# A change to a kernel

A Trainium2 kernel in raw Bass. Each change is traced through the code before it is run; then its result is given, and at the end why.

## The inputs

The reference program's inputs, by name, type and shape:

~~~text
x: float32 [64, 128, 256]
adj: int32 [64, 128, 128]
L0_gnn_ln1_g: float32 [256]
L0_gnn_ln1_b: float32 [256]
L0_gnn_ln2_g: float32 [256]
L0_gnn_ln2_b: float32 [256]
L0_gnn_wq: float32 [256, 256]
L0_gnn_bq: float32 [256]
L0_gnn_wk: float32 [256, 256]
L0_gnn_bk: float32 [256]
L0_gnn_wv: float32 [256, 256]
L0_gnn_bv: float32 [256]
L0_gnn_wo: float32 [256, 256]
L0_gnn_bo: float32 [256]
L0_gnn_w1: float32 [256, 1024]
L0_gnn_b1: float32 [1024]
L0_gnn_w2: float32 [1024, 256]
L0_gnn_b2: float32 [256]
L1_gnn_Wq: float32 [256, 256]
L1_gnn_Wk: float32 [256, 256]
L1_gnn_Wv: float32 [256, 256]
L1_gnn_Wo: float32 [256, 256]
L1_gnn_bo: float32 [256]
L1_gnn_gamma: float32 [256]
L1_gnn_beta: float32 [256]
~~~

## The kernel

This version passes the check below. Parts that the changes do not touch are left out, as marked.

~~~python
import concourse.bass as bass
from concourse import mybir
from contextlib import ExitStack
GRAPHS, NODES, D = 64, 128, 256
HEADS = 8
HD = D // HEADS
HIDDEN = 4 * D
PER = 4
GROUPS = GRAPHS // PER
TOK = PER * NODES
KT = D // 128
HT = HIDDEN // 128
HPT = 128 // HD
EPS = 1e-5
SCALE0 = 1.0 / float(HD) ** 0.5
SCALE1 = 1.0 / float(D) ** 0.5
MASKED = -1.0e30
CONSTS = 4
SPLIT = {n: i + 1 for i, n in enumerate(("wk", "wq", "wv", "wo", "w2", "w1", "qk1", "vo1"))}
ALL = slice(None)
LN_STEPS = 14
def build(nc, x, adj, ln1_g, ln1_b, ln2_g, ln2_b, wq, bq, wk, bk, wv, bv, wo, bo, w1, b1, w2, b2,
          wq1, wk1, wv1, wo1, bo1, gamma, beta, out):
    f32, f32r, i32 = mybir.dt.float32, mybir.dt.float32r, mybir.dt.int32
    ALU, ACT, AX = mybir.AluOpType, mybir.ActivationFunctionType, mybir.AxisListType
# ... lines 26 to 28 left out
    with ExitStack() as ctx:
        def sb(name, shape, dt=f32):
            return ctx.enter_context(nc.sbuf_tensor(name, shape, dt))
        def sem(name):
            return ctx.enter_context(nc.semaphore(name))
        def parts(name, shape):
            return sb(name + "_hi", shape, f32r), sb(name + "_lo", shape, f32r)
# ... lines 36 to 44 left out
        ident = sb("ident", [128, 128])
# ... lines 46 to 54 left out
        nx = sb("nx", [128, PER, D])
        qT = parts("qT", [128, KT, TOK])
        k_diag = parts("k_diag", [128, KT, HPT, TOK])
        v_one = sb("v_one", [128, PER, HEADS, HD + 1])
        p_s = sb("p_s", [128, 2, HEADS, NODES])
        neg_max = sb("neg_max", [128, 2, HEADS])
        pT = sb("pT", [128, 2, HEADS, NODES])
        rsum = sb("rsum", [128, 2, HEADS])
        attn = sb("attn", [128, 2, D])
        bv_cols = attn[:, 0, :].rearrange("p (t n) -> p t n", t=KT)
        attnT = parts("attnT", [128, 2, KT, NODES])
        x1 = sb("x1", [128, PER, D])
        n2T = parts("n2T", [128, KT, TOK])
        h_f = sb("h_f", [128, 2, TOK])
        hT = parts("hT", [128, HT, TOK])
        x2 = sb("x2", [128, PER, D])
        p1 = sb("p1", [128, PER, NODES])
        neg_max1 = sb("neg_max1", [128, PER])
        sum1 = sb("sum1", [128, PER])
        rsum1 = sb("rsum1", [128, PER])
        y = sb("y", [128, PER, D])
        x2T = [part[:, 0:KT, :] for part in hT]
        nxT = [part[:, KT:2 * KT, :] for part in hT]
        x2T_f = p_s[:, 0, :, :].rearrange("p h n -> p (h n)").rearrange("p (t n) -> p t n", t=KT)
        tT = p_s[:, 1, :, :].rearrange("p h n -> p (h n)").rearrange("p (t n) -> p t n", t=KT)
        vo = pT[:, 0, :, :].rearrange("p h n -> p (h n)").rearrange("p (b d) -> p b d", b=PER)
        p1T = pT[:, 1, 0:PER, :]
        raw = {"wk": x1[:, 0:KT, :], "wq": x1[:, KT:2 * KT, :]}
        raw["wv"], raw["wo"] = (h_f[:, i, :].rearrange("p (t n) -> p t n", t=KT) for i in range(2))
        raw["w1"] = pT[:, :, :, :].rearrange("p a h n -> p (a h n)").rearrange("p (t n) -> p t n", t=KT)
        raw["w2"] = p_s[:, :, :, :].rearrange("p a h n -> p (a h n)").rearrange("p (t n) -> p t n", t=HT)
        raw["wq1"], raw["wk1"] = x2[:, 0:KT, :], x2[:, KT:2 * KT, :]
        raw["wv1"], raw["wo1"] = y[:, 0:KT, :], y[:, KT:2 * KT, :]
        l1_T = {"wq1": raw["wv"], "wk1": raw["wo"], "wv1": raw["wq1"]}
        lns = {n: dict(stats=sb(f"stats{n}", [128, PER, 6]), mv=sb(f"mv{n}", [128, PER, 2]),
                       ve=sb(f"ve{n}", [128, PER]), rstd=sb(f"rstd{n}", [128, PER]),
                       shift=sb(f"shift{n}", [128, PER])) for n in (1, 2, 3)}
        bank = [ctx.enter_context(nc.psum_tensor(f"bank{i}", [128, 512], f32)) for i in range(8)]
# ... lines 93 to 110 left out
        pe_x2T = sem("pe_x2T")
# ... lines 112 to 118 left out
        act_pT, act_attnT = sem("act_pT"), sem("act_attnT")
        act_n2T = sem("act_n2T")
        act_h = sem("act_h")
        act_x2T, act_t, act_vo = sem("act_x2T"), sem("act_t"), sem("act_vo")
# ... lines 123 to 126 left out
        dve_pT, dve_r, dve_attn = sem("dve_pT"), sem("dve_r"), sem("dve_attn")
        dve_x1 = sem("dve_x1")
        dve_attnT = sem("dve_attnT")
        dve_n2T = sem("dve_n2T")
        dve_h_hi, dve_h = sem("dve_h_hi"), sem("dve_h")
        dve_x2 = sem("dve_x2")
        dve_x2T_hi, dve_x2T = sem("dve_x2T_hi"), sem("dve_x2T")
# ... lines 134 to 136 left out
        dve_y = sem("dve_y")
# ... lines 138 to 155 left out
        def _(sp):
            def load_x(g):
                sp.wait_ge(ln_dve[1], LN_STEPS * g)
                sp.wait_ge(pool_xbo, g)
                sp.dma_start(xs[:, :, :], x_v[g]).then_inc(x_load, 16)
            def load_adj(g):
                sp.wait_ge(pool_bias, 4 * g)
                sp.dma_start(adj_i[:, :, :], adj_v[g]).then_inc(adj_load, 16)
            def load_weight(n, dst, src):
                sp.dma_start(dst, src.rearrange("(t p) n -> p t n", p=128)).then_inc(w_load[n], 16)
            def store(g):
                sp.wait_ge(pool_out, 2 * g + 2)
                sp.dma_start(out_v[g], y[:, :, :]).then_inc(out_store, 16)
# ... lines 169 to 186 left out
            for half, finished, count in ((0, pool_out, 2 * GROUPS), (1, dve_out, 2)):
                b = slice(2 * half, 2 * half + 2)
                sp.wait_ge(finished, count)
                sp.dma_start(out_v[GROUPS - 1][:, b], y[:, b, :]).then_inc(out_store, 16)
            sp.wait_ge(out_store, 16 * (GROUPS + 1))
        @block.tensor
        def _(pe):
            mm, tr = nc.tensor.matmul, nc.tensor.transpose
            def mm3(out, a, b, first=True, last=True):
                (a_hi, a_lo), (b_hi, b_lo) = a, b
                mm(out, a_hi, b_hi, start=first, stop=False)
                mm(out, a_hi, b_lo, start=False, stop=False)
                return mm(out, a_lo, b_hi, start=False, stop=last)
            def both(p, *index):
                return [part[index] for part in p]
            def shift_columns(dst, w, b, cols_out):
                for m in range(cols_out):
                    for t in range(KT):
                        last = mm(dst[:, m:m + 1], w[:, t, 128 * m:128 * m + 128], b[:, t:t + 1],
                                  start=(t == 0), stop=(t == KT - 1))
                return last
            def shifts_kq():
                pe.wait_ge(ln1_load, LN1_ALL)
                for i, n in enumerate(("wk", "wq")):
                    pe.wait_ge(w_load[n], 16)
                    last = shift_columns(bank[6][:, KT * i:KT * i + KT], raw[n], cols["ln1_b"], KT)
                last.then_inc(pe_shift, 1)
            def shift_v():
                pe.wait_ge(w_load["wv"], 16)
                shift_columns(bank[7][:, 0:KT], raw["wv"], cols["ln1_b"], KT).then_inc(pe_shift, 1)
            def shift_bo():
                pe.wait_ge(dve_shift, 6)
                pe.wait_ge(w_load["wo"], 16)
                for t in range(KT):
                    last = mm(bank[7][:, 0:D], bv_cols[:, t, :], raw["wo"][:, t, :], start=(t == 0), stop=(t == KT - 1))
                last.then_inc(pe_shift, 1)
            def shifts_up():
                pe.wait_ge(dve_shift, 3)
                pe.wait_ge(w_load["w1"], 16)
                pe.wait_ge(col_load, COLS_ALL)
                shift_columns(bank[6], raw["w1"], cols["ln2_b"], HT).then_inc(pe_shift, 1)
            def l1_transpose(i):
                pe.wait_ge(w_load["l1"], L1_ALL)
                pe.wait_ge(dve_shift, 8)
                if i == 2:
                    pe.wait_ge(dve_l1, 1)
                for c in range(KT):
                    for r in range(KT):
                        last = tr(bank[7 - i % 2][:, D * c + 128 * r:D * c + 128 * r + 128],
                                  raw[("wq1", "wk1", "wv1")[i]][:, r, 128 * c:128 * c + 128], ident[:, :])
                last.then_inc(pe_l1, 1)
            def l1_product(k):
                pe.wait_ge(dve_l1, 2 + k)
                n, rhs = (("wq1", l1_T["wk1"]), ("wv1", raw["wo1"]))[k]
                for m in range(KT):
                    for c in range(KT):
                        last = mm(bank[6 + k][:, D * m:D * m + D], l1_T[n][:, c, 128 * m:128 * m + 128],
                                  rhs[:, c, :], start=(c == 0), stop=(c == KT - 1))
                last.then_inc(pe_l1_mm, 1)
            def weights(step):
                if step == 1:
                    l1_transpose(0)
                    l1_transpose(1)
                if step == 2:
                    l1_product(0)
                    l1_transpose(2)
                if step == 3:
                    l1_product(1)
            def nodes(b):
                return slice(128 * b, 128 * b + 128)
            def norm_transpose(g):
                pe.wait_ge(ln_dve[1], LN_STEPS * g + LN_STEPS)
                pe.wait_ge(act_pT, 4 * g)
                pe.wait_ge(dve_pT, 4 * g)
                for t in range(KT):
                    for b in range(PER):
                        last = tr(bank[2 + t][:, nodes(b)], nx[:, b, 128 * t:128 * t + 128], ident[:, :])
                last.then_inc(pe_nxT, 1)
            def project_k(g, m):
                pe.wait_ge(dve_nxT, 2 * g + 2)
                for t in range(KT):
                    last = mm3(bank[2 + m][:, :], both(wk_p, ALL, t, nodes(m)), both(nxT, ALL, t),
                               t == 0, t == KT - 1)
                last.then_inc(pe_k, 1)
            def project_q(g):
                pe.wait_ge(dve_s, 4 * g)
                for m in range(KT):
                    for t in range(KT):
                        last = mm3(bank[m][:, :], both(wq_p, ALL, t, nodes(m)), both(nxT, ALL, t),
                                   t == 0, t == KT - 1)
                    last.then_inc(pe_q, 1)
            def project_v(g):
                pe.wait_ge(dve_attn, 4 * g)
                pe.wait_ge(dve_x1, 4 * g)
                for half in range(2):
                    for b in (2 * half, 2 * half + 1):
                        for t in range(KT):
                            last = mm3(bank[4 + half][:, D * (b % 2):D * (b % 2) + D],
                                       both(nxT, ALL, t, nodes(b)), both(wv_p, ALL, t), t == 0, t == KT - 1)
                    last.then_inc(pe_v, 1)
# ... lines 287 to 295 left out
            def p_transpose(g, b):
                if b > 0:
                    pe.wait_ge(act_pT, 4 * g + b)
                    pe.wait_ge(dve_pT, 4 * g + b)
                for h in range(HEADS):
                    if h % HPT == 0:
# ... lines 302 to 304 left out
            def attend(g, b):
                pe.wait_ge(act_pT, 4 * g + b + 1)
                pe.wait_ge(dve_pT, 4 * g + b + 1)
                pe.wait_ge(act_v, 2 * g + 2)
                pe.wait_ge(dve_attn, 4 * g + b)
# ... lines 310 to 313 left out
            def attn_transpose(g, b):
                pe.wait_ge(dve_attn, 4 * g + b + 1)
                pe.wait_ge(dve_x1, 4 * g + b)
                for t in range(KT):
                    last = tr(bank[5][:, nodes(t)], attn[:, b % 2, 128 * t:128 * t + 128], ident[:, :])
                last.then_inc(pe_attnT, 1)
            def out_project(g, b):
                pe.wait_ge(dve_attnT, 4 * g + b + 1)
                for t in range(KT):
                    last = mm3(bank[5][:, 0:D], both(attnT, ALL, b % 2, t), both(wo_p, ALL, t), t == 0, t == KT - 1)
                last.then_inc(pe_wo, 1)
            def n2_transpose(g):
                pe.wait_ge(ln_dve[2], LN_STEPS * g + LN_STEPS)
                pe.wait_ge(dve_y, 4 * g)
                for t in range(KT):
                    for b in range(PER):
                        last = tr(bank[6 + t][:, nodes(b)], nx[:, b, 128 * t:128 * t + 128], ident[:, :])
                last.then_inc(pe_n2T, 1)
            def mlp_up(g, j):
                if j == 0:
                    pe.wait_ge(dve_n2T, 2 * g + 2)
                elif j >= 2:
                    pe.wait_ge(act_h, HT * g + j - 1)
                for t in range(KT):
                    last = mm3(bank[6 + j % 2][:, :], both(w1_p, ALL, t, nodes(j)), both(n2T, ALL, t),
                               t == 0, t == KT - 1)
                last.then_inc(pe_up, 1)
            def mlp_down(g, b):
                if b < 2:
                    pe.wait_ge(act_h, HT * g + HT - 1 + b)
                else:
                    pe.wait_ge(dve_x2, 4 * g + b - 1)
                for j in range(HT):
                    if b == 0:
                        pe.wait_ge(dve_h, HT * g + j + 1)
                    last = mm3(bank[6 + b % 2][:, 0:D], both(hT, ALL, j, nodes(b)), both(w2_p, ALL, j),
                               j == 0, j == HT - 1)
                last.then_inc(pe_down, 1)
            def x2_transpose(g):
                pe.wait_ge(dve_x2, 4 * g + 4)
                for t in range(KT):
                    for b in range(PER):
                        last = tr(bank[6 + t][:, nodes(b)], x2[:, b, 128 * t:128 * t + 128], ident[:, :])
                last.then_inc(pe_x2T, 1)
            def t_project(g):
                pe.wait_ge(dve_x2T, 2 * g + 2)
                for m in range(KT):
                    for t in range(KT):
                        last = mm3(bank[6 + m][:, :], both(qk1_p, ALL, t, nodes(m)), both(x2T, ALL, t),
                                   t == 0, t == KT - 1)
                    last.then_inc(pe_t, 1)
            def scores1(g):
                pe.wait_ge(act_t, g + 1)
                pe.wait_ge(dve_t, g + 1)
                for b in range(PER):
                    for t in range(KT):
                        last = mm(bank[6][:, nodes(b)], tT[:, t, nodes(b)], x2T_f[:, t, nodes(b)],
                                  start=(t == 0), stop=(t == KT - 1))
                last.then_inc(pe_s1, 1)
            def vo_project(g, half):
                if half == 1:
                    pe.wait_ge(dve_s1, g + 1)
                for b in (2 * half, 2 * half + 1):
                    for t in range(KT):
                        last = mm3(bank[7 - half][:, D * (b % 2):D * (b % 2) + D], both(x2T, ALL, t, nodes(b)),
                                   both(vo1_p, ALL, t), t == 0, t == KT - 1)
                last.then_inc(pe_vo, 1)
            def p1_transpose(g):
                pe.wait_ge(act_p1, 4 * g + 4)
                for b in range(PER):
                    last = tr(bank[0][:, nodes(b)], p1[:, b, :], ident[:, :])
                last.then_inc(pe_p1T, 1)
            def attend1(g):
                pe.wait_ge(dve_p1T, g + 1)
                pe.wait_ge(act_vo, g + 1)
                pe.wait_ge(dve_vo, g + 1)
                for half in range(2):
                    for b in (2 * half, 2 * half + 1):
                        last = mm(bank[6 + half][:, 256 * (b % 2):256 * (b % 2) + 256], p1T[:, b, :], vo[:, b, :],
                                  start=True, stop=True)
                    last.then_inc(pe_av1, 1)
            def turn(gp, ga, gb):
                P, A, B = gp is not None, ga is not None, gb is not None
                if B:
                    for j in range(HT):
                        if A and j == HT - 1:
                            scores(ga, 0)
                        mlp_up(gb, j)
                for k in range(PER + 1):
                    if A and (k or not B) and k < PER:
                        scores(ga, k)
                    if A and k >= 1:
                        p_transpose(ga, k - 1)
                    if A and k >= 2:
                        attn_transpose(ga, k - 2)
                    if B and k < PER:
                        mlp_down(gb, k)
                    if B and k == PER:
                        x2_transpose(gb)
                    if A and not B:
                        weights(k)
                    if A and k >= 1:
                        attend(ga, k - 1)
                    if A and k >= 2:
                        out_project(ga, k - 2)
                if P:
                    norm_transpose(gp)
                if B:
                    t_project(gb)
                if A:
                    attn_transpose(ga, PER - 1)
                if P:
                    project_k(gp, 0)
                if B:
                    scores1(gb)
                if A:
                    out_project(ga, PER - 1)
                if B:
                    vo_project(gb, 0)
                    vo_project(gb, 1)
                    p1_transpose(gb)
                if P:
                    project_k(gp, 1)
                if B:
                    attend1(gb)
                if P:
                    project_q(gp)
                if A:
                    n2_transpose(ga)
                if P:
                    project_v(gp)
            shifts_kq()
            pe.wait_ge(consts, CONSTS)
            norm_transpose(0)
            shift_v()
            for m in range(KT):
                pe.wait_ge(dve_lo, SPLIT["wk"])
                project_k(0, m)
            pe.wait_ge(dve_lo, SPLIT["wq"])
            project_q(0)
            shift_bo()
            pe.wait_ge(dve_lo, SPLIT["wv"])
            project_v(0)
            shifts_up()
            turn(1, 0, None)
            turn(2, 1, 0)
            with pe.Fori(2, GROUPS - 1) as g:
                turn(g + 1, g, g - 1)
            turn(None, GROUPS - 1, GROUPS - 2)
            turn(None, None, GROUPS - 1)
        @block.scalar
        def _(act):
            run = nc.scalar.activation
            for loads, loaded in ((ln1_loads, ln1_load), (col_loads, col_load)):
                for dst, src in loads:
                    with nc.allow_non_contiguous_dma(reason="a bias vector onto partitions"):
                        act.dma_start(dst[:, :], src.rearrange("(t p) -> p t", p=128)).then_inc(loaded, 16)
            def identity(dst, src, **kw):
                return run(dst, src, ACT.Identity, **kw)
            def high(n, w, gain=None):
                act.wait_ge(w_load[n], 16)
                if gain is None:
                    last = run(w[0][:, :, :], raw[n], ACT.Copy)
                else:
                    for t in range(KT):
                        last = run(w[0][:, t, :], raw[n][:, t, :], ACT.Copy, scale=gain[:, t:t + 1])
                last.then_inc(act_hi, 1)
            def weights(step):
                if step == 0:
                    act.wait_ge(dve_lo, SPLIT["w1"])
                if step in (2, 3):
                    k = step - 2
                    w, scale = ((qk1_p, SCALE1), (vo1_p, 1.0))[k]
                    act.wait_ge(pe_l1_mm, 1 + k)
                    run(w[0][:, :, :], bank[6 + k][:, :].rearrange("p (m d) -> p m d", m=KT), ACT.Copy,
                        scale=scale).then_inc(act_hi, 1)
            def nxT_copy(g):
                act.wait_ge(pe_nxT, g + 1)
                for t in range(KT):
                    identity(nxT[0][:, t, :], bank[2 + t][:, :]).then_inc(act_nxT, 1)
            def k_copy(g, m):
                act.wait_ge(pe_k, 2 * g + m + 1)
                if m == 0:
                    act.wait_ge(pe_s, 4 * g)
                for r in range(HPT):
                    s = slice(HD * r, HD * r + HD)
                    run(k_diag[0][s, m, r, :], bank[2 + m][s, :], ACT.Identity, bias=cols["bk"][s, m:m + 1]).then_inc(act_k, 1)
            def q_copy(g):
                for t in range(KT):
                    act.wait_ge(pe_q, 2 * g + t + 1)
                    run(qT[0][:, t, :], bank[t][:, :], ACT.Identity, bias=cols["bq"][:, t:t + 1]).then_inc(act_q, 1)
            def v_copy(g):
                act.wait_ge(pe_av, 4 * g)
                for half in range(2):
                    act.wait_ge(pe_v, 2 * g + half + 1)
                    identity(v_one[:, 2 * half:2 * half + 2, :, 0:HD],
                             bank[4 + half][:, :].rearrange("p (b h d) -> p b h d", b=2, h=HEADS)).then_inc(act_v, 1)
            def exps(g, b):
                act.wait_ge(dve_s, 4 * g + b + 1)
                for h in range(HEADS):
                    last = run(p_s[:, b % 2, h, :], p_s[:, b % 2, h, :], ACT.Exp, scale=-1.0,
                               bias=neg_max[:, b % 2, h:h + 1])
                    if h % HPT == HPT - 1:
                        last.then_inc(act_p, 1)
            def pT_copy(g, b):
                act.wait_ge(pe_pT, 4 * g + b + 1)
                act.wait_ge(pe_av, 4 * g + max(b - 1, 0))
                run(pT[:, b % 2, 0:HPT, :], bank[2][:, :].rearrange("p (h n) -> p h n", h=HPT),
                    ACT.Identity).then_inc(act_pT, 1)
            def attnT_copy(g, b):
                act.wait_ge(pe_attnT, 4 * g + b + 1)
                act.wait_ge(pe_wo, 4 * g + max(b - 1, 0))
                run(attnT[0][:, b % 2, :, :], bank[5][:, 0:D].rearrange("p (t n) -> p t n", t=KT),
                    ACT.Identity).then_inc(act_attnT, 1)
            def n2T_copy(g):
                act.wait_ge(pe_n2T, g + 1)
                for t in range(KT):
                    identity(n2T[0][:, t, :], bank[6 + t][:, :]).then_inc(act_n2T, 1)
            def gelu(g, j):
                act.wait_ge(pe_up, HT * g + j + 1)
                act.wait_ge(dve_h, HT * g + max(j - 1, 0))
                run(h_f[:, j % 2, :], bank[6 + j % 2][:, :], ACT.Gelu, bias=b1_c[:, j:j + 1]).then_inc(act_h, 1)
            def x2T_copy(g):
                act.wait_ge(pe_x2T, g + 1)
                for t in range(KT):
                    identity(x2T_f[:, t, :], bank[6 + t][:, :]).then_inc(act_x2T, 1)
            def t_copy(g):
                act.wait_ge(pe_t, 2 * g + 1)
                run(tT[:, 0, :], bank[6][:, :], ACT.Identity).then_inc(act_t, 1)
            def exps1(g):
                act.wait_ge(dve_s1, g + 1)
                act.wait_ge(dve_r1, g)
                for b in range(PER):
                    run(p1[:, b, :], p1[:, b, :], ACT.Exp, scale=-1.0, bias=neg_max1[:, b:b + 1],
                        accum_out=sum1[:, b:b + 1]).then_inc(act_p1, 1)
            def vo_copy(g):
                act.wait_ge(pe_vo, 2 * g + 1)
                run(vo[:, 0:2, :], bank[7][:, :].rearrange("p (b d) -> p b d", b=2), ACT.Identity).then_inc(act_vo, 1)
            def turn(gp, ga, gb):
                P, A, B = gp is not None, ga is not None, gb is not None
                if B:
                    for j in range(HT):
                        gelu(gb, j)
                for k in range(PER + 1):
                    if A and k >= 1:
                        pT_copy(ga, k - 1)
                    if A and k >= 2:
                        attnT_copy(ga, k - 2)
                    if A and k < PER:
                        exps(ga, k)
                    if A and not B:
                        weights(k)
                if B:
                    x2T_copy(gb)
                if P:
                    nxT_copy(gp)
                if B:
                    t_copy(gb)
                if A:
                    attnT_copy(ga, PER - 1)
                if B:
                    exps1(gb)
                    vo_copy(gb)
                if P:
                    k_copy(gp, 0)
                    k_copy(gp, 1)
                if A:
                    run(gelu_probe[:, :], minus_half[:, 0:1], ACT.Gelu)
                if P:
                    q_copy(gp)
                if A:
                    n2T_copy(ga)
                if P:
                    v_copy(gp)
            act.wait_ge(consts, 3)
            run(gelu_probe[:, :], minus_half[:, 0:1], ACT.Copy)
            act.wait_ge(ln1_load, LN1_ALL)
            high("wk", wk_p, cols["ln1_g"])
            act.wait_ge(dve_shift, 1)
            high("wq", wq_p, ln1_gs)
            nxT_copy(0)
# ... lines 595 to 612 left out
        def _(dve):
            V = nc.vector
            V.memset(v_one[:, :, :, :], 1.0).then_inc(consts, 1)
            V.memset(minus_half[:, :], -0.5).then_inc(consts, 1)
            def low(dst, src, hi, gain=None):
                if gain is None:
                    return V.tensor_tensor(dst, src, hi.bitcast(f32), ALU.subtract)
                return V.scalar_tensor_tensor(out=dst, in0=src, scalar=gain, in1=hi.bitcast(f32),
                                              op0=ALU.mult, op1=ALU.subtract)
            def shifts_kq():
                dve.wait_ge(col_load, COLS_ALL)
                dve.wait_ge(pe_shift, 1)
                V.tensor_tensor(cols["bk"][:, :], bank[6][:, 0:KT], cols["bk"][:, :], ALU.add).then_inc(dve_shift, 1)
                V.tensor_tensor(cols["bq"][:, :], bank[6][:, KT:2 * KT], cols["bq"][:, :], ALU.add).then_inc(dve_shift, 1)
                dve.wait_ge(dve_shift, 3)
                V.tensor_scalar(cols["bq"][:, :], cols["bq"][:, :], SCALE0, None, ALU.mult).then_inc(dve_shift, 1)
            def shift_v():
                dve.wait_ge(pe_shift, 2)
                V.tensor_tensor(cols["bv"][:, :], bank[7][:, 0:KT], cols["bv"][:, :], ALU.add).then_inc(dve_shift, 1)
                dve.wait_ge(dve_shift, 5)
                V.tensor_copy(bv_cols, cols["bv"][:, :, None].to_broadcast([128, KT, 128])).then_inc(dve_shift, 1)
            def shift_bo():
                dve.wait_ge(pe_shift, 3)
                dve.wait_ge(row_load, ROWS_ALL)
                V.tensor_tensor(rows["bo"][:, :], bank[7][:, 0:D], rows["bo"][:, :], ALU.add).then_inc(dve_shift, 1)
            def shifts_up():
                dve.wait_ge(pe_shift, 4)
                V.tensor_tensor(b1_c[:, :], bank[6][:, 0:HT], b1_c[:, :], ALU.add).then_inc(dve_shift, 1)
            def low_weight(n, w, gain=None):
                dve.wait_ge(act_hi, SPLIT[n])
                if gain is None:
                    last = low(w[1][:, :, :], raw[n], w[0][:, :, :])
                else:
                    for t in range(KT):
                        last = low(w[1][:, t, :], raw[n][:, t, :], w[0][:, t, :], gain[:, t:t + 1])
                last.then_inc(dve_lo, 1)
            def l1_copy(i, n):
                dve.wait_ge(pe_l1, 1 + i)
                if i == 0:
                    dve.wait_ge(dve_lo, SPLIT["wo"])
                V.tensor_copy(l1_T[n], bank[7 - i % 2][:, :].rearrange("p (c d) -> p c d", c=KT)).then_inc(dve_l1, 1)
            def l1_low(k, n, w, scale):
                dve.wait_ge(act_hi, SPLIT[n])
                low(w[1][:, :, :], bank[6 + k][:, :].rearrange("p (m d) -> p m d", m=KT), w[0][:, :, :],
                    scale).then_inc(dve_lo, 1)
            def weights(step):
                if step == 0:
                    low_weight("w1", w1_p, cols["ln2_g"])
                    shifts_up()
                    dve.wait_ge(dve_lo, SPLIT["w1"])
                if step == 1:
                    l1_copy(0, "wq1")
                    l1_copy(1, "wk1")
                if step == 2:
                    l1_copy(2, "wv1")
                if step == 3:
                    l1_low(0, "qk1", qk1_p, SCALE1)
                if step == 4:
                    l1_low(1, "vo1", vo1_p, 1.0)
# ... lines 672 to 691 left out
            def moments1(g):
                dve.wait_ge(x_load, 16 * g + 16)
                moments(1, g, xs)
            def norm1(g, first=False):
                if not first:
                    dve.wait_ge(pe_n2T, g - 1)
                normed(1, g, xs, nx)
            def nxT_low(g):
                for t in range(KT):
                    dve.wait_ge(act_nxT, 2 * g + t + 1)
                    low(nxT[1][:, t, :], bank[2 + t][:, :], nxT[0][:, t, :]).then_inc(dve_nxT, 1)
            def low_biased(dst, src, bias, hi):
                return V.scalar_tensor_tensor(out=dst, in0=src, scalar=bias, in1=hi.bitcast(f32),
                                              op0=ALU.add, op1=ALU.subtract)
            def k_low(g, m):
                dve.wait_ge(act_k, 8 * g + 4 * m + 4)
                for r in range(HPT):
                    s = slice(HD * r, HD * r + HD)
                    low_biased(k_diag[1][s, m, r, :], bank[2 + m][s, :], cols["bk"][s, m:m + 1],
                               k_diag[0][s, m, r, :]).then_inc(dve_k, 1)
            def q_low(g):
                for t in range(KT):
                    dve.wait_ge(act_q, 2 * g + t + 1)
                    low_biased(qT[1][:, t, :], bank[t][:, :], cols["bq"][:, t:t + 1], qT[0][:, t, :]).then_inc(dve_q, 1)
            def biased(g, b):
                dve.wait_ge(pe_s, 4 * g + b + 1)
# ... lines 718 to 726 left out
            def pT_copy(g, b):
                dve.wait_ge(pe_pT, 4 * g + b + 1)
                dve.wait_ge(pe_av, 4 * g + max(b - 1, 0))
                V.tensor_copy(pT[:, b % 2, HPT:HEADS, :],
                              bank[3][:, :].rearrange("p (h n) -> p h n", h=HPT)).then_inc(dve_pT, 1)
            def normalise(g, b):
                dve.wait_ge(pe_av, 4 * g + b + 1)
                dve.wait_ge(pe_attnT, 4 * g + max(b - 1, 0))
                av = bank[4][:, 0:HEADS * (HD + 1)].rearrange("p (h d) -> p h d", h=HEADS)
                V.reciprocal(rsum[:, b % 2, :], av[:, :, HD]).then_inc(dve_r, 1)
                dve.wait_ge(dve_r, 4 * g + b + 1)
                V.tensor_tensor(attn[:, b % 2, :].rearrange("p (h d) -> p h d", h=HEADS), av[:, :, 0:HD],
                                rsum[:, b % 2, :, None].to_broadcast([128, HEADS, HD]), ALU.mult).then_inc(dve_attn, 1)
            def residual1(g, b, first=False):
                dve.wait_ge(pe_wo, 4 * g + b + 1)
                if b == 0:
                    dve.wait_ge(pool_xbo, g + 1)
                if not first:
                    dve.wait_ge(dve_x2, 4 * g + b - 3)
                V.tensor_tensor(x1[:, b, :], bank[5][:, 0:D], x_bo[:, b, :], ALU.add).then_inc(dve_x1, 1)
            def moments2(g):
                dve.wait_ge(dve_x1, 4 * g + 4)
                moments(2, g, x1)
            def norm2(g):
                normed(2, g, x1, nx)
            def attnT_low(g, b):
                dve.wait_ge(act_attnT, 4 * g + b + 1)
                dve.wait_ge(pe_wo, 4 * g + max(b - 1, 0))
                low(attnT[1][:, b % 2, :, :], bank[5][:, 0:D].rearrange("p (t n) -> p t n", t=KT),
                    attnT[0][:, b % 2, :, :]).then_inc(dve_attnT, 1)
            def n2T_low(g):
                for t in range(KT):
                    dve.wait_ge(act_n2T, 2 * g + t + 1)
                    low(n2T[1][:, t, :], bank[6 + t][:, :], n2T[0][:, t, :]).then_inc(dve_n2T, 1)
            def h_split(g, j):
                dve.wait_ge(act_h, HT * g + j + 1)
                V.tensor_copy(hT[0][:, j, :], h_f[:, j % 2, :]).then_inc(dve_h_hi, 1)
                dve.wait_ge(dve_h_hi, HT * g + j + 1)
                low(hT[1][:, j, :], h_f[:, j % 2, :], hT[0][:, j, :]).then_inc(dve_h, 1)
            def residual2(g, b):
                dve.wait_ge(pe_down, 4 * g + b + 1)
                if b == 0:
                    dve.wait_ge(pool_x1b, g + 1)
                    dve.wait_ge(dve_y, 4 * g)
                V.tensor_tensor(x2[:, b, :], bank[6 + b % 2][:, 0:D], x1[:, b, :], ALU.add).then_inc(dve_x2, 1)
            def x2T_split(g):
                for t in range(KT):
                    dve.wait_ge(act_x2T, 2 * g + t + 1)
                    V.tensor_copy(x2T[0][:, t, :], x2T_f[:, t, :]).then_inc(dve_x2T_hi, 1)
                    dve.wait_ge(dve_x2T_hi, 2 * g + t + 1)
                    low(x2T[1][:, t, :], x2T_f[:, t, :], x2T[0][:, t, :]).then_inc(dve_x2T, 1)
            def t_copy(g):
                dve.wait_ge(pe_t, 2 * g + 2)
                V.tensor_copy(tT[:, 1, :], bank[7][:, :]).then_inc(dve_t, 1)
            def biased1(g):
                dve.wait_ge(pe_s1, g + 1)
                dve.wait_ge(pool_pen1, g + 1)
                dve.wait_ge(pe_p1T, g)
                dve.sem_inc(stand_dve, 1)
                for b in range(PER):
                    last = V.tensor_tensor_reduce(p1[:, b, :], bank[6][:, NODES * b:NODES * b + NODES],
                                                  pen1[:, b, :], -1.0, -3.0 * MASKED, ALU.add, ALU.min, neg_max1[:, b:b + 1])
                last.then_inc(dve_s1, 1)
            def vo_copy(g):
                dve.wait_ge(pe_vo, 2 * g + 2)
                V.tensor_copy(vo[:, 2:4, :], bank[6][:, :].rearrange("p (b d) -> p b d", b=2)).then_inc(dve_vo, 1)
            def p1T_copy(g):
                dve.wait_ge(pe_p1T, g + 1)
                V.tensor_copy(p1T, bank[0][:, :].rearrange("p (b n) -> p b n", b=PER)).then_inc(dve_p1T, 1)
                dve.wait_ge(act_p1, 4 * g + 4)
                V.reciprocal(rsum1[:, :], sum1[:, :]).then_inc(dve_r1, 1)
            def residual3(g):
# ... lines 799 to 801 left out
                for b in range(PER):
                    if b % 2 == 0:
                        dve.wait_ge(pe_av1, 2 * g + b // 2 + 1)
                    V.scalar_tensor_tensor(out=y[:, b, :], in0=bank[6 + b // 2][:, D * (b % 2):D * (b % 2) + D],
                                           scalar=rsum1[:, b:b + 1], in1=x2[:, b, :],
                                           op0=ALU.mult, op1=ALU.add).then_inc(dve_y, 1)
            def moments3(g):
                dve.wait_ge(dve_y, 4 * g + 4)
                moments(3, g, y)
            def norm3(g):
                normed(3, g, y, y)
            def finish_last():
                half = y[:, 2:4, :]
                dve.wait_ge(ln_dve[3], LN_STEPS * GROUPS)
                V.tensor_tensor(half, half, rows["gamma"][:, None, :].to_broadcast([128, 2, D]), ALU.mult).then_inc(dve_out, 1)
                dve.wait_ge(dve_out, 1)
                V.tensor_tensor(half, half, rows["beta"][:, None, :].to_broadcast([128, 2, D]), ALU.add).then_inc(dve_out, 1)
            def turn(gp, ga, gb, gc):
                P, A, B, C = gp is not None, ga is not None, gb is not None, gc is not None
                if B:
                    for j in range(HT):
                        if A and j == 2:
                            q_low(ga)
                        if A and j == HT - 1:
                            biased(ga, 0)
                        h_split(gb, j)
                for k in range(PER + 1):
                    if A and (k or not B) and k < PER:
                        biased(ga, k)
                    if A and k >= 1:
                        pT_copy(ga, k - 1)
                    if A and k >= 2:
                        attnT_low(ga, k - 2)
                    if A and not B:
                        weights(k)
                    if P and k == 0:
                        moments1(gp)
                    if C and k == 1:
                        moments3(gc)
                    if B and k < PER:
                        residual2(gb, k)
                    if B and k == PER:
                        x2T_split(gb)
                    if A and k >= 1:
                        normalise(ga, k - 1)
                    if A and k >= 2:
                        residual1(ga, k - 2, not B)
                    if P and k == 1:
                        norm1(gp)
                    if C and k == 2:
                        norm3(gc)
                if P:
                    nxT_low(gp)
                if B:
                    t_copy(gb)
                if A:
                    attnT_low(ga, PER - 1)
                if B:
                    biased1(gb)
                if A:
                    residual1(ga, PER - 1, not B)
                    moments2(ga)
                if B:
                    vo_copy(gb)
                    p1T_copy(gb)
                if A:
                    norm2(ga)
                if B:
                    residual3(gb)
                if P:
                    k_low(gp, 0)
                if A:
                    n2T_low(ga)
                if P:
                    k_low(gp, 1)
            moments1(0)
            dve.wait_ge(ln1_load, LN1_ALL)
            V.tensor_scalar(ln1_gs[:, :], cols["ln1_g"][:, :], SCALE0, None, ALU.mult).then_inc(dve_shift, 1)
            norm1(0, first=True)
            low_weight("wk", wk_p, cols["ln1_g"])
            nxT_low(0)
            shifts_kq()
# ... lines 884 to 905 left out
        def _(pool):
            P = nc.gpsimd
            P.memset(ident[:, :], 0.0).then_inc(consts, 1)
            pool.wait_ge(consts, 3)
            P.affine_select(out=ident[:, :], in_=ident[:, :], compare_op=ALU.not_equal, fill=1.0, base=0,
                            pattern=[[-1, 128]], channel_multiplier=1).then_inc(consts, 1)
            P.memset(k_diag[0][:, :, :, :].bitcast(f32), 0.0).then_inc(k_zero, 1)
            def rstd(n, g):
                pool.wait_ge(ln_dve[n], LN_STEPS * g + 9)
                P.tensor_tensor(lns[n]["rstd"][:, :], lns[n]["ve"][:, :], minus_half[:, :], ALU.pow).then_inc(ln_pool[n], 1)
            def bias(g):
                pool.wait_ge(adj_load, 16 * g + 16)
                pool.wait_ge(pool_pen1, g)
                pool.sem_inc(stand_pool, 1)
                P.tensor_copy(adj_f[:, :, :], adj_i[:, :, :]).then_inc(pool_adj, 1)
                pool.wait_ge(pool_adj, g + 1)
                pool.sem_inc(stand_pool, 1)
                P.tensor_scalar(pen0, adj_f[:, :, :], 0.0, MASKED, ALU.is_le, ALU.mult).then_inc(pool_bias, 1)
                pool.wait_ge(dve_s, 4 * g)
                pool.sem_inc(stand_pool, 1)
                P.tensor_scalar(bias0[:, :, :], adj_f[:, :, :], 0.1, None, ALU.mult).then_inc(pool_bias, 1)
                pool.wait_ge(pool_bias, 4 * g + 2)
                P.tensor_tensor(bias0[:, :, :], bias0[:, :, :], adj_f[:, :, :], ALU.mult).then_inc(pool_bias, 1)
                pool.wait_ge(pool_bias, 4 * g + 3)
                P.tensor_tensor(bias0[:, :, :], bias0[:, :, :], pen0, ALU.add).then_inc(pool_bias, 1)
            def x_plus_bo(g):
                pool.wait_ge(x_load, 16 * g + 16)
                pool.wait_ge(dve_x1, 4 * g)
                P.tensor_tensor(x_bo[:, :, :], xs[:, :, :],
                                rows["bo"][:, None, :].to_broadcast([128, PER, D]), ALU.add).then_inc(pool_xbo, 1)
            def mask1(g):
                pool.wait_ge(dve_s1, g)
                pool.sem_inc(stand_pool, 1)
                P.tensor_scalar(pen1[:, :, :], adj_f[:, :, :], 0.0, MASKED, ALU.is_equal, ALU.mult).then_inc(pool_pen1, 1)
            def x1_plus_b2(g):
                pool.wait_ge(ln_dve[2], LN_STEPS * g + LN_STEPS)
                P.tensor_tensor(x1[:, :, :], x1[:, :, :],
                                rows["b2"][:, None, :].to_broadcast([128, PER, D]), ALU.add).then_inc(pool_x1b, 1)
            def x2_plus_bo(g):
                pool.wait_ge(pe_x2T, g + 1)
                P.tensor_tensor(x2[:, :, :], x2[:, :, :],
                                rows["bo1"][:, None, :].to_broadcast([128, PER, D]), ALU.add).then_inc(pool_x2b, 1)
            def finish(g, graphs=PER):
                pool.wait_ge(ln_dve[3], LN_STEPS * g + LN_STEPS - PER + graphs)
                P.tensor_tensor(y[:, 0:graphs, :], y[:, 0:graphs, :],
                                rows["gamma"][:, None, :].to_broadcast([128, graphs, D]), ALU.mult).then_inc(pool_out, 1)
                pool.wait_ge(pool_out, 2 * g + 1)
                P.tensor_tensor(y[:, 0:graphs, :], y[:, 0:graphs, :],
                                rows["beta"][:, None, :].to_broadcast([128, graphs, D]), ALU.add).then_inc(pool_out, 1)
            def turn(gp, ga, gb, gc):
                P, A, B, C = gp is not None, ga is not None, gb is not None, gc is not None
                if P:
                    rstd(1, gp)
                if C:
                    rstd(3, gc)
                    finish(gc)
                if B:
                    x2_plus_bo(gb)
                if A:
                    rstd(2, ga)
                    x1_plus_b2(ga)
                if P:
                    x_plus_bo(gp)
                if A:
                    mask1(ga)
                if P:
                    bias(gp)
            rstd(1, 0)
            P.memset(k_diag[1][:, :, :, :].bitcast(f32), 0.0).then_inc(k_zero, 1)
            bias(0)
            pool.wait_ge(dve_shift, 7)
            x_plus_bo(0)
            turn(1, 0, None, None)
            turn(2, 1, 0, None)
            turn(3, 2, 1, 0)
            with pool.Fori(3, GROUPS - 1) as g:
                turn(g + 1, g, g - 1, g - 2)
            turn(None, GROUPS - 1, GROUPS - 2, GROUPS - 3)
            turn(None, None, GROUPS - 1, GROUPS - 2)
            rstd(3, GROUPS - 1)
            finish(GROUPS - 1, PER // 2)
_INS = ['x', 'adj', 'L0_gnn_ln1_g', 'L0_gnn_ln1_b', 'L0_gnn_ln2_g', 'L0_gnn_ln2_b', 'L0_gnn_wq', 'L0_gnn_bq',
# ... lines 988 to 990 left out
def kernel(**inputs):
# ... lines 992 to 997 left out
    for name in _INS:
        a = _np.ascontiguousarray(inputs[name])
        arrays[f"in_{name}"] = a
        args.append(nc.dram_tensor(f"in_{name}", a.shape, _mybir.dt.from_np(a.dtype), kind="ExternalInput").ap())
    args.append(nc.dram_tensor("out_0", (GRAPHS, NODES, D), _mybir.dt.float32, kind="ExternalOutput").ap())
# ... lines 1003 to 1006 left out
~~~

## The check

Each version is built for the chip and then run in the instruction-level simulator with its race detector on. The run must end, and the outputs must be finite and agree with the reference within bounds. A version can fail by a data race, a semaphore race, a deadlock, NaN or inf, wrong values, a read of memory that it has not written, or a refusal by the build. The simulator fills memory that was never written with NaN and refuses most reads of bytes that still belong to an earlier tile.

## Change 1, to the kernel above

~~~diff
--- before.py
+++ after.py
@@ -75,10 +75,13 @@
         y = sb("y", [128, PER, D])
         x2T = [part[:, 0:KT, :] for part in hT]
         nxT = [part[:, KT:2 * KT, :] for part in hT]
+        last_x2T = qT
         x2T_f = p_s[:, 0, :, :].rearrange("p h n -> p (h n)").rearrange("p (t n) -> p t n", t=KT)
         tT = p_s[:, 1, :, :].rearrange("p h n -> p (h n)").rearrange("p (t n) -> p t n", t=KT)
         vo = pT[:, 0, :, :].rearrange("p h n -> p (h n)").rearrange("p (b d) -> p b d", b=PER)
         p1T = pT[:, 1, 0:PER, :]
+        x2T_steps = [(6, slice(0, TOK))]
+        last_x2T_steps = [(2, slice(NODES * b, NODES * b + NODES)) for b in range(PER)]
         raw = {"wk": x1[:, 0:KT, :], "wq": x1[:, KT:2 * KT, :]}
         raw["wv"], raw["wo"] = (h_f[:, i, :].rearrange("p (t n) -> p t n", t=KT) for i in range(2))
         raw["w1"] = pT[:, :, :, :].rearrange("p a h n -> p (a h n)").rearrange("p (t n) -> p t n", t=KT)
@@ -244,6 +247,8 @@
                                   rhs[:, c, :], start=(c == 0), stop=(c == KT - 1))
                 last.then_inc(pe_l1_mm, 1)
             def weights(step):
+                if step == 0:
+                    shifts_up()
                 if step == 1:
                     l1_transpose(0)
                     l1_transpose(1)
@@ -322,12 +327,16 @@
                 for t in range(KT):
                     last = mm3(bank[5][:, 0:D], both(attnT, ALL, b % 2, t), both(wo_p, ALL, t), t == 0, t == KT - 1)
                 last.then_inc(pe_wo, 1)
-            def n2_transpose(g):
+            def n2_transpose(g, first_bank):
                 pe.wait_ge(ln_dve[2], LN_STEPS * g + LN_STEPS)
-                pe.wait_ge(dve_y, 4 * g)
+                if first_bank == 6:
+                    pe.wait_ge(dve_y, 4 * g)
+                else:
+                    pe.wait_ge(act_pT, 4 * g + 4)
+                    pe.wait_ge(dve_pT, 4 * g + 4)
                 for t in range(KT):
                     for b in range(PER):
-                        last = tr(bank[6 + t][:, nodes(b)], nx[:, b, 128 * t:128 * t + 128], ident[:, :])
+                        last = tr(bank[first_bank + t][:, nodes(b)], nx[:, b, 128 * t:128 * t + 128], ident[:, :])
                 last.then_inc(pe_n2T, 1)
             def mlp_up(g, j):
                 if j == 0:
@@ -349,14 +358,14 @@
                     last = mm3(bank[6 + b % 2][:, 0:D], both(hT, ALL, j, nodes(b)), both(w2_p, ALL, j),
                                j == 0, j == HT - 1)
                 last.then_inc(pe_down, 1)
-            def x2_transpose(g):
-                pe.wait_ge(dve_x2, 4 * g + 4)
-                for t in range(KT):
-                    for b in range(PER):
-                        last = tr(bank[6 + t][:, nodes(b)], x2[:, b, 128 * t:128 * t + 128], ident[:, :])
+            def x2_transpose(g, graphs=range(PER), first_bank=6):
+                pe.wait_ge(dve_x2, 4 * g + graphs[-1] + 1)
+                for t in range(KT):
+                    for b in graphs:
+                        last = tr(bank[first_bank + t][:, nodes(b)], x2[:, b, 128 * t:128 * t + 128], ident[:, :])
                 last.then_inc(pe_x2T, 1)
-            def t_project(g):
-                pe.wait_ge(dve_x2T, 2 * g + 2)
+            def t_project(g, x2T, steps):
+                pe.wait_ge(dve_x2T, 2 * g + 2 * len(steps))
                 for m in range(KT):
                     for t in range(KT):
                         last = mm3(bank[6 + m][:, :], both(qk1_p, ALL, t, nodes(m)), both(x2T, ALL, t),
@@ -370,7 +379,7 @@
                         last = mm(bank[6][:, nodes(b)], tT[:, t, nodes(b)], x2T_f[:, t, nodes(b)],
                                   start=(t == 0), stop=(t == KT - 1))
                 last.then_inc(pe_s1, 1)
-            def vo_project(g, half):
+            def vo_project(g, half, x2T):
                 if half == 1:
                     pe.wait_ge(dve_s1, g + 1)
                 for b in (2 * half, 2 * half + 1):
@@ -394,6 +403,7 @@
                     last.then_inc(pe_av1, 1)
             def turn(gp, ga, gb):
                 P, A, B = gp is not None, ga is not None, gb is not None
+                xT, steps = (x2T, x2T_steps) if A else (last_x2T, last_x2T_steps)
                 if B:
                     for j in range(HT):
                         if A and j == HT - 1:
@@ -408,8 +418,10 @@
                         attn_transpose(ga, k - 2)
                     if B and k < PER:
                         mlp_down(gb, k)
-                    if B and k == PER:
+                    if B and A and k == PER:
                         x2_transpose(gb)
+                    if B and not A and k >= 1:
+                        x2_transpose(gb, [k - 1], 2)
                     if A and not B:
                         weights(k)
                     if A and k >= 1:
@@ -419,7 +431,7 @@
                 if P:
                     norm_transpose(gp)
                 if B:
-                    t_project(gb)
+                    t_project(gb, xT, steps)
                 if A:
                     attn_transpose(ga, PER - 1)
                 if P:
@@ -429,8 +441,8 @@
                 if A:
                     out_project(ga, PER - 1)
                 if B:
-                    vo_project(gb, 0)
-                    vo_project(gb, 1)
+                    vo_project(gb, 0, xT)
+                    vo_project(gb, 1, xT)
                     p1_transpose(gb)
                 if P:
                     project_k(gp, 1)
@@ -439,7 +451,7 @@
                 if P:
                     project_q(gp)
                 if A:
-                    n2_transpose(ga)
+                    n2_transpose(ga, 6 if P else 2)
                 if P:
                     project_v(gp)
             shifts_kq()
@@ -454,7 +466,6 @@
             shift_bo()
             pe.wait_ge(dve_lo, SPLIT["wv"])
             project_v(0)
-            shifts_up()
             turn(1, 0, None)
             turn(2, 1, 0)
             with pe.Fori(2, GROUPS - 1) as g:
@@ -525,18 +536,19 @@
                 act.wait_ge(pe_wo, 4 * g + max(b - 1, 0))
                 run(attnT[0][:, b % 2, :, :], bank[5][:, 0:D].rearrange("p (t n) -> p t n", t=KT),
                     ACT.Identity).then_inc(act_attnT, 1)
-            def n2T_copy(g):
+            def n2T_copy(g, first_bank):
                 act.wait_ge(pe_n2T, g + 1)
                 for t in range(KT):
-                    identity(n2T[0][:, t, :], bank[6 + t][:, :]).then_inc(act_n2T, 1)
+                    identity(n2T[0][:, t, :], bank[first_bank + t][:, :]).then_inc(act_n2T, 1)
             def gelu(g, j):
                 act.wait_ge(pe_up, HT * g + j + 1)
                 act.wait_ge(dve_h, HT * g + max(j - 1, 0))
                 run(h_f[:, j % 2, :], bank[6 + j % 2][:, :], ACT.Gelu, bias=b1_c[:, j:j + 1]).then_inc(act_h, 1)
-            def x2T_copy(g):
-                act.wait_ge(pe_x2T, g + 1)
-                for t in range(KT):
-                    identity(x2T_f[:, t, :], bank[6 + t][:, :]).then_inc(act_x2T, 1)
+            def x2T_copy(g, steps):
+                for i, (first_bank, cols_in) in enumerate(steps):
+                    act.wait_ge(pe_x2T, g + i + 1)
+                    for t in range(KT):
+                        identity(x2T_f[:, t, cols_in], bank[first_bank + t][:, cols_in]).then_inc(act_x2T, 1)
             def t_copy(g):
                 act.wait_ge(pe_t, 2 * g + 1)
                 run(tT[:, 0, :], bank[6][:, :], ACT.Identity).then_inc(act_t, 1)
@@ -564,7 +576,7 @@
                     if A and not B:
                         weights(k)
                 if B:
-                    x2T_copy(gb)
+                    x2T_copy(gb, x2T_steps if A else last_x2T_steps)
                 if P:
                     nxT_copy(gp)
                 if B:
@@ -582,7 +594,7 @@
                 if P:
                     q_copy(gp)
                 if A:
-                    n2T_copy(ga)
+                    n2T_copy(ga, 6 if P else 2)
                 if P:
                     v_copy(gp)
             act.wait_ge(consts, 3)
@@ -754,10 +766,10 @@
                 dve.wait_ge(pe_wo, 4 * g + max(b - 1, 0))
                 low(attnT[1][:, b % 2, :, :], bank[5][:, 0:D].rearrange("p (t n) -> p t n", t=KT),
                     attnT[0][:, b % 2, :, :]).then_inc(dve_attnT, 1)
-            def n2T_low(g):
+            def n2T_low(g, first_bank):
                 for t in range(KT):
                     dve.wait_ge(act_n2T, 2 * g + t + 1)
-                    low(n2T[1][:, t, :], bank[6 + t][:, :], n2T[0][:, t, :]).then_inc(dve_n2T, 1)
+                    low(n2T[1][:, t, :], bank[first_bank + t][:, :], n2T[0][:, t, :]).then_inc(dve_n2T, 1)
             def h_split(g, j):
                 dve.wait_ge(act_h, HT * g + j + 1)
                 V.tensor_copy(hT[0][:, j, :], h_f[:, j % 2, :]).then_inc(dve_h_hi, 1)
@@ -769,12 +781,12 @@
                     dve.wait_ge(pool_x1b, g + 1)
                     dve.wait_ge(dve_y, 4 * g)
                 V.tensor_tensor(x2[:, b, :], bank[6 + b % 2][:, 0:D], x1[:, b, :], ALU.add).then_inc(dve_x2, 1)
-            def x2T_split(g):
-                for t in range(KT):
-                    dve.wait_ge(act_x2T, 2 * g + t + 1)
-                    V.tensor_copy(x2T[0][:, t, :], x2T_f[:, t, :]).then_inc(dve_x2T_hi, 1)
-                    dve.wait_ge(dve_x2T_hi, 2 * g + t + 1)
-                    low(x2T[1][:, t, :], x2T_f[:, t, :], x2T[0][:, t, :]).then_inc(dve_x2T, 1)
+            def x2T_split(g, x2T, i, cols_in):
+                for t in range(KT):
+                    dve.wait_ge(act_x2T, 2 * g + 2 * i + t + 1)
+                    V.tensor_copy(x2T[0][:, t, cols_in], x2T_f[:, t, cols_in]).then_inc(dve_x2T_hi, 1)
+                    dve.wait_ge(dve_x2T_hi, 2 * g + 2 * i + t + 1)
+                    low(x2T[1][:, t, cols_in], x2T_f[:, t, cols_in], x2T[0][:, t, cols_in]).then_inc(dve_x2T, 1)
             def t_copy(g):
                 dve.wait_ge(pe_t, 2 * g + 2)
                 V.tensor_copy(tT[:, 1, :], bank[7][:, :]).then_inc(dve_t, 1)
@@ -840,8 +852,10 @@
                         moments3(gc)
                     if B and k < PER:
                         residual2(gb, k)
-                    if B and k == PER:
-                        x2T_split(gb)
+                    if B and A and k == PER:
+                        x2T_split(gb, x2T, 0, x2T_steps[0][1])
+                    if B and not A and k >= 1:
+                        x2T_split(gb, last_x2T, k - 1, last_x2T_steps[k - 1][1])
                     if A and k >= 1:
                         normalise(ga, k - 1)
                     if A and k >= 2:
@@ -871,7 +885,7 @@
                 if P:
                     k_low(gp, 0)
                 if A:
-                    n2T_low(ga)
+                    n2T_low(ga, 6 if P else 2)
                 if P:
                     k_low(gp, 1)
             moments1(0)
~~~

### Trace

1. The hunks in order.
   - Buffers: `last_x2T = qT`, plus the tables `x2T_steps` (bank 6, all 512 columns) and `last_x2T_steps` (bank 2, four slices of 128 columns).
   - PE `weights`: step 0 now calls `shifts_up` (bank 6, `pe_shift`), and the prologue call is removed.
   - `n2_transpose`: takes `first_bank`; with 2 it waits on `act_pT`/`dve_pT` in place of `dve_y`.
   - `x2_transpose`: takes a graph list and a bank, and increments `pe_x2T` once per call.
   - `t_project` and `vo_project`: take the x2T buffer; the `dve_x2T` target becomes 2g + 2·len(steps).
   - PE `turn`: with B and not A, one `x2_transpose` per k = 1..4 into banks 2 and 3; `n2_transpose(ga, 6 if P else 2)`.
   - ACT: `n2T_copy` and `x2T_copy` follow these banks and steps.
   - DVE: `n2T_low` and `x2T_split` do the same.
   - Pool has no hunk.

2. `shifts_up` moved. PE increments `pe_shift` in `shifts_kq` (1), `shift_v` (2), `shift_bo` (3) and now in `weights(0)` of `turn(1, 0, None)` (4). DVE waits for 4 in its own `weights(0)`, after `biased(0, 0)`, which needs `pe_s` 1. PE issues `scores(0, 0)` before `weights(0)`, so the printed lines show no cycle (scores is partly left out). `l1_transpose` waits `dve_shift` 8, and the eighth increment is the DVE `shifts_up`.

3. Could pT, which holds `raw["w1"]`, be overwritten while the moved matmuls read it? ACT's guard `dve_lo >= SPLIT["w1"]` does not cover the PE read. Its `pT_copy(0, 0)` also waits `pe_pT` 1, however, and that comes from a PE instruction queued after `shifts_up`. The Trainium skill's TensorE page states that matmuls start and complete in program order. DVE `pT_copy` has the same `pe_pT` wait. The read is protected.

4. `n2_transpose(15, 2)` in `turn(None, 15, 14)`. Banks 2 and 3 were last read by the two `pT_copy` functions of b = 3. The waits are `act_pT` 64 and `dve_pT` 64, which are exactly their last increments. No `norm_transpose` or `project_k` runs there because P is false. ACT and DVE receive the same value 2, so the banks agree.

5. The dropped `dve_y` wait guarded banks 6 and 7 against `residual3(14)`. The next writer is `mlp_up(15, 0)`, which waits `dve_n2T` 32. DVE issues `residual3(14)` before `n2T_low(15)`, and its queue is strict FIFO. The base relies on that kind of order too: `l1_low` reads bank 7 and is followed only by `ln_dve[2]` before `n2_transpose(0)`. The place is ordered through DVE's sequence.

6. Counts for the last turn, g = 15. Before it, `pe_x2T` is 15, `act_x2T` 30 and `dve_x2T` 30.
   - The transposes make `pe_x2T` 16, 17, 18, 19, and ACT waits 15 + i + 1, the same values.
   - ACT increments twice per step, reaching 38; DVE waits 30 + 2i + t + 1, so 31..38.
   - `t_project` waits 30 + 2·4 = 38.
   - `x2_transpose` waits `dve_x2` 61, 62, 63, 64.
   PE at k = 1 needs `residual2(15, 0)`, issued by DVE at k = 0. At k = 4 it needs `residual2(15, 3)`, issued at k = 3, before `x2T_split` step 2. The counts do not block.

7. New buffer. qT is a pair of f32r tensors [128, 2, 512], the shape that `t_project` and `vo_project` index. Its last readers are the scores of group 15 in the preceding turn, older on PE than the transpose that DVE reaches through `act_x2T`. The old x2T aliases hT, which `mlp_down` still reads; the separate buffer shares no bytes with it. All 512 columns are written by the four steps before `t_project`.

8. Do PE and ACT meet in banks 2 and 3? PE writes columns 0..127 for graph 0, then `pe_x2T` 16 lets ACT read them from both banks. PE's next call, graph 1, waits only `dve_x2` 62, from `residual2(15, 1)`. DVE issues that before `x2T_split` step 0, so it implies nothing about `act_x2T`. The graph 1 write to columns 128..255 is thus unordered with ACT's graph 0 read of the same bank and partitions; DVE's split reads SBUF only. The PSUM page says disjoint columns of one bank still collide. `mlp_down(15, 2)` stands between them and makes an actual overlap in time unlikely, but no semaphore orders the pair.

9. Who else waits on `pe_x2T`, whose meaning changed? Pool does, in `x2_plus_bo(g)`: `pool.wait_ge(pe_x2T, g + 1)`, then `P.tensor_tensor(x2[:, :, :], x2[:, :, :], ...)`, which writes all four graphs in place. For g = 0..14 the single increment follows all eight transposes, and those waited for all four residuals. For g = 15 the target is 16, and 16 is now reached after graph 0 alone.

10. Does an earlier Pool wait hide this? Pool's last full turn runs `rstd(3, 14)`, `finish(14)`, then `x2_plus_bo(15)`. `finish(14)` waits `ln_dve[3]` = 14·14 + 14 = 210, completed by DVE `norm3(14)` at k = 2, after `residual2(15, 2)`. So graphs 0 to 2 of x2 are written by then. `residual2(15, 3)` is issued at k = 3 and waits only `pe_down` 64. It writes `x2[:, 3, :]`, and nothing orders it with Pool's read and write of those bytes. It has no Pool wait beyond b = 0.

11. PE has the same conflict. `x2_transpose(15, [3], 2)` waits `dve_x2` 64 and reads `x2[:, 3, ...]`; Pool has no wait for `pe_x2T` 19, and PE has none for `pool_x2b` here. The graph 2 transpose reads `x2[:, 2, ...]` likewise unordered with Pool's write. If Pool comes first, graph 3 loses `bo1` when the residual overwrites it, or the transposed x2 contains `bo1`. The hidden lines of residual3 come after all of these accesses and cannot order them.

12. The remaining bank uses hold. `t_project(15)` writes banks 6 and 7, last read by `residual2(15, 2)` and `(15, 3)`; the graph 3 transpose waited `dve_x2` 64. `p1_transpose` keeps bank 0.

13. Weighing. No deadlock, size problem or illegal operand appears. The Pool update of x2 under a wait that the first of four transposes satisfies is an unordered write against DVE and PE on the same SBUF bytes, whatever the schedule. The bank 2 and 3 overlap is a second unordered pair. Wrong values would be only a consequence. The expected first failure is a data race in the last turn.

Verdict before the run: it fails with a data race (chance of passing: 4 in 100).

### Result

The version failed with a data race.

~~~text
PsumBankConflict: PSUM bank conflict (core 0): PE WRITE(bank2) and the earlier Activation READ(bank2) both use PSUM bank 2, partitions 0-31, and nothing orders them: the earlier instruction is Activation instruction #1182 and engine PE is only synchronized with Activation instructions through #1181.
Prior Instruction I-2767 : ACT Activation wait:S[pe_x2T]>=16 out=[dt.float32@p_s_set:[[2048, 128], [1, 128]]] in=[dt.float32@bank2_set:[[512, 128], [1, 128]], 0, 1, 0] func=ActivationFunctionType.Identity  update:S[act_x2T]++1
Current Instruction I-2099 :  PE Matmult wait:S[dve_x2]>=62 out=[dt.float32@bank2_set+128:[[512, 128], [1, 128]]] in=[dt.float32@ident_set:[[128, 128], [1, 128]], dt.float32@x2_set+256:[[1024, 128], [1, 128]]] start_tensor_calc=True stop_tensor_calc=True is_transpose=True tile_size=(128, 128) tile_position=(0, 0) 
~~~

## Trying a fix

Step 8: PE's `dve_x2` 62 transpose into bank2+128 is unordered with ACT #1182, graph 0's `pe_x2T` 16 read. Graph b needs `act_x2T` 2g + 2b, first 32. Steps 9 to 11 name the same slip: Pool's `pe_x2T` target must become 19.

~~~diff
--- before.py
+++ after.py
@@ -361,4 +361,6 @@
             def x2_transpose(g, graphs=range(PER), first_bank=6):
                 pe.wait_ge(dve_x2, 4 * g + graphs[-1] + 1)
+                if graphs[0] > 0:
+                    pe.wait_ge(act_x2T, 2 * g + 2 * graphs[0])
                 for t in range(KT):
                     for b in graphs:
@@ -956,6 +958,6 @@
                 P.tensor_tensor(x1[:, :, :], x1[:, :, :],
                                 rows["b2"][:, None, :].to_broadcast([128, PER, D]), ALU.add).then_inc(pool_x1b, 1)
-            def x2_plus_bo(g):
-                pool.wait_ge(pe_x2T, g + 1)
+            def x2_plus_bo(g, steps):
+                pool.wait_ge(pe_x2T, g + steps)
                 P.tensor_tensor(x2[:, :, :], x2[:, :, :],
                                 rows["bo1"][:, None, :].to_broadcast([128, PER, D]), ALU.add).then_inc(pool_x2b, 1)
@@ -975,5 +977,5 @@
                     finish(gc)
                 if B:
-                    x2_plus_bo(gb)
+                    x2_plus_bo(gb, 1 if A else PER)
                 if A:
                     rstd(2, ga)
~~~

PE waits for `act_x2T` 32, 34 and 36 before graphs 1 to 3, so ACT has left both banks. ACT needs only earlier `pe_x2T` increments, so no cycle appears. Pool's target 19 follows every transpose, each behind its residual. Earlier groups keep target g + 1. The left-out `residual3` lines likely wait for `pool_x2b`; another reader of `pe_x2T` there, or a second hidden fault, is the remaining risk. Chance of passing: 88 in 100.

The patched version passed the check.

The pass confirms that the reported bank pair is closed, but no run tested the Pool hunk alone, and the patched version was not run on a chip. The patch cures the fault by ordering. It gives up transposing one graph while ACT copies the one before. "must become 19" is too strong: `act_x2T` 38 would order Pool as well. The forecast's `pool_x2b` wait rests on left-out lines.

## Why change 1 failed

The Trainium skill's PSUM page sets the rule: two engines stay apart per bank and quadrant, even at disjoint columns. Before the change all eight transposes preceded the one increment, and `t_project` waited past ACT's copies. For Pool, a wait must follow the last piece it depends on.

On a chip the page says a real overlap raises `PSUM_COLLISION` and gives wrong reads; for the reported pair `mlp_down(15, 2)` makes one unlikely, not excluded.

The trace in hindsight. Step 8 decided the case. Step 13 ranked its pair second, behind Pool's x2 update; the run stopped at the bank pair.

Step 5 is false in "followed only by `ln_dve[2]` before `n2_transpose(0)`": PE also waits `dve_nxT` 4 in `project_k(1, 0)` and `dve_attnT` 4 in `out_project(0, 3)`, both incremented after `l1_low`.

The second fault, of steps 9 to 11, follows from the code, but no run shows it; the patched version mends it in the same patch. Step 2 rested partly on the left-out `scores`, as did step 7, and step 10 on `normed`.

To carry over. When one batch of PE writes is split into several, each announced to a reader, check that every later write to the same PSUM bank and quadrant is ordered after the earlier piece's reader, even at other columns, and recheck every other waiter on the announcing semaphore.
